# Tail of the expert loop: the last step, the accumulator drain and the output path reworked into column halves

A Trainium2 kernel in raw Bass, reviewed for correctness before it was run.

## The reference

~~~python
import numpy as np
import jax
import jax.numpy as jnp
def _softmax(x, axis=-1):
    return jax.nn.softmax(x, axis=axis)
def _gelu(x):
    return jax.nn.gelu(x, approximate=True)
def _silu(x):
    return jax.nn.silu(x)
def _sigmoid(x):
    return jax.nn.sigmoid(x)
def _layernorm(x, axis=-1, eps=1e-05):
    m = jnp.mean(x, axis=axis, keepdims=True)
    v = jnp.var(x, axis=axis, keepdims=True)
    return (x - m) / jnp.sqrt(v + eps)
def _scatter_add(tgt, idx, src, axis=0):
    return tgt.at[idx].add(src)
def _segment_sum(src, seg, n):
    return jax.ops.segment_sum(src, seg, n)
kernel_name = 'mk_flamingo_gated_d1_seqx_r8_9b2ece'
def setup_inputs(seed: int=0):
    np.random.seed(seed)
    _w = jnp.asarray
    def _rec_inputs():
        import jax
        import jax.numpy as jnp
        _rk = jax.random.key(seed)
        x = -0.0003929 + 0.9999 * jax.random.normal(jax.random.fold_in(_rk, 1), (2, 512, 128), jnp.float32)
        _lenS = 512 - jax.random.randint(jax.random.fold_in(_rk, 7), (2,), 0, max(1, 512 // 4) + 1, jnp.int32)
        _lenS2 = 77 - jax.random.randint(jax.random.fold_in(_rk, 8), (2,), 0, max(1, 77 // 4) + 1, jnp.int32)
        _ctx_1024P = jax.random.normal(jax.random.fold_in(_rk, 11), (2, 16, 128), jnp.float32)
        _ctx_1024c = jax.random.dirichlet(jax.random.fold_in(_rk, 511), 0.3 * jnp.ones((16,), jnp.float32), (2, 77))
        _ctx_1024t = jnp.einsum('bsk,bkd->bsd', _ctx_1024c, _ctx_1024P)
        _ctx_1024t = _ctx_1024t * jax.lax.rsqrt(jnp.mean(jnp.square(_ctx_1024t)) + 1e-12) * 0.953939
        ctx_1024 = 2.81802e-05 + 1.00001 * (_ctx_1024t + 0.3 * jax.random.normal(jax.random.fold_in(_rk, 611), (2, 77, 128), jnp.float32))
        _g = jax.random.normal(jax.random.fold_in(_rk, 9001), (2, 1), jnp.float32)
        _g = jnp.sign(_g) * jnp.maximum(jnp.abs(_g), 1.0) + (_g == 0) * 1.0
        g_xattn = _g[0]
        g_ffn = _g[1]
        return (x, ctx_1024, g_xattn, g_ffn)
    x, ctx_1024, g_xattn, g_ffn = _rec_inputs()
    def _L0_xattn_setup():
        import jax, jax.numpy as jnp
        import numpy as np
        EMBED = 128
        B, I, J = (8, 256, 256)
        SCALE = EMBED ** (-0.5)
        key = jax.random.key(seed)
        ks = jax.random.split(key, 5)
        s = EMBED ** (-0.5)
        return {'q_in': jax.random.normal(ks[0], (B, I, EMBED), dtype=jnp.float32), 'k_v': jax.random.normal(ks[1], (B, J, EMBED), dtype=jnp.float32), 'Wq': jax.random.normal(ks[2], (EMBED, EMBED), dtype=jnp.float32) * s, 'bq': jnp.zeros((EMBED,), dtype=jnp.float32), 'Wk': jax.random.normal(ks[3], (EMBED, EMBED), dtype=jnp.float32) * s, 'bk': jnp.zeros((EMBED,), dtype=jnp.float32), 'Wv': jax.random.normal(ks[4], (EMBED, EMBED), dtype=jnp.float32) * s, 'bv': jnp.zeros((EMBED,), dtype=jnp.float32)}
    _L0_xattn_all = _L0_xattn_setup()
    _L0_xattn_in = {k: v for k, v in _L0_xattn_all.items() if k in ('Wq', 'bq', 'Wk', 'bk', 'Wv', 'bv')}
    del _L0_xattn_all
    def _L0_ffn_setup():
        import jax, jax.numpy as jnp
        import numpy as np
        TOP_K = 2
        key = jax.random.key(seed)
        k1, k2, k3, k4 = jax.random.split(key, 4)
        B, T, D, H, E = (2, 256, 128, 256, 8)
        x = jax.random.normal(k1, (B, T, D), dtype=jnp.float32)
        w12 = jax.random.normal(k2, (E, 2 * H, D), dtype=jnp.float32) * D ** (-0.5)
        w3 = jax.random.normal(k3, (E, D, H), dtype=jnp.float32) * H ** (-0.5)
        gate_w = jax.random.normal(k4, (E, D), dtype=jnp.float32) * D ** (-0.5)
        return {'x': x, 'w12': w12, 'w3': w3, 'gate_w': gate_w}
    _L0_ffn_all = _L0_ffn_setup()
    _L0_ffn_in = {k: v for k, v in _L0_ffn_all.items() if k in ('w12', 'w3', 'gate_w')}
    del _L0_ffn_all
    return {'x': x, 'ctx_1024': ctx_1024, 'g_xattn': g_xattn, 'g_ffn': g_ffn, 'L0_xattn_Wq': _L0_xattn_in['Wq'], 'L0_xattn_bq': _L0_xattn_in['bq'], 'L0_xattn_Wk': _L0_xattn_in['Wk'], 'L0_xattn_bk': _L0_xattn_in['bk'], 'L0_xattn_Wv': _L0_xattn_in['Wv'], 'L0_xattn_bv': _L0_xattn_in['bv'], 'L0_ffn_w12': _L0_ffn_in['w12'], 'L0_ffn_w3': _L0_ffn_in['w3'], 'L0_ffn_gate_w': _L0_ffn_in['gate_w']}
def reference(x, ctx_1024, g_xattn, g_ffn, L0_xattn_Wq, L0_xattn_bq, L0_xattn_Wk, L0_xattn_bk, L0_xattn_Wv, L0_xattn_bv, L0_ffn_w12, L0_ffn_w3, L0_ffn_gate_w):
    import jax
    import jax.numpy as jnp
    def _L0_xattn_ref(q_in, k_v, Wq, bq, Wk, bk, Wv, bv):
        import jax, jax.numpy as jnp
        import numpy as np
        EMBED = 128
        B, I, J = (8, 256, 256)
        SCALE = EMBED ** (-0.5)
        q = q_in @ Wq + bq
        k = k_v @ Wk + bk
        v = k_v @ Wv + bv
        sim = jnp.einsum('bid,bjd->bij', q, k) * SCALE
        attn = jax.nn.softmax(sim, axis=-1)
        out = jnp.einsum('bij,bjd->bid', attn, v)
        return out
    def _L0_ffn_ref(x, w12, w3, gate_w):
        import jax, jax.numpy as jnp
        import numpy as np
        TOP_K = 2
        E = gate_w.shape[0]
        H = w3.shape[-1]
        scores = jnp.einsum('btd,ed->bte', x, gate_w)
        topk_scores, topk_idx = jax.lax.top_k(scores, TOP_K)
        topk_probs = jax.nn.softmax(topk_scores, axis=-1)
        total_probs = jnp.sum(jax.nn.one_hot(topk_idx, E, dtype=topk_probs.dtype) * topk_probs[..., None], axis=-2)
        h12 = jnp.einsum('btd,ehd->bteh', x, w12)
        h1, h2 = (h12[..., :H], h12[..., H:])
        hidden = jax.nn.silu(h1) * h2
        expert_out = jnp.einsum('bteh,edh->bted', hidden, w3)
        y = jnp.sum(total_probs[..., None] * expert_out, axis=-2)
        return y
    x = x + jnp.tanh(g_xattn[0]) * _L0_xattn_ref(_layernorm(x, axis=-1), ctx_1024, L0_xattn_Wq, L0_xattn_bq, L0_xattn_Wk, L0_xattn_bk, L0_xattn_Wv, L0_xattn_bv)
    x = x + jnp.tanh(g_ffn[0]) * _L0_ffn_ref(_layernorm(x, axis=-1), L0_ffn_w12, L0_ffn_w3, L0_ffn_gate_w)
    return x
_drawn_inputs = setup_inputs
def setup_inputs(seed=0):
    import zlib
    import numpy as np
    out = dict(_drawn_inputs(seed))
    spreads = {'L0_xattn_bq': (0.0, 0.1), 'L0_xattn_bk': (0.0, 0.1), 'L0_xattn_bv': (0.0, 0.1)}
    factors = {}
    for name, (base, spread) in spreads.items():
        noise = np.random.default_rng([zlib.crc32(name.encode()), seed]).standard_normal(out[name].shape)
        drawn = base * np.exp(spread * noise) if base else spread * noise
        out[name] = jnp.asarray(drawn.astype(out[name].dtype))
    for name, factor in factors.items():
        out[name] = (out[name] * factor).astype(out[name].dtype)
    return out
~~~

## The kernel before

This version passed the check below.

~~~python
import concourse.bass as bass
from concourse import mybir
from contextlib import ExitStack
F32 = mybir.dt.float32
F32R = mybir.dt.float32r
BF16 = mybir.dt.bfloat16
U32 = mybir.dt.uint32
ALU = mybir.AluOpType
ACT = mybir.ActivationFunctionType
AX = mybir.AxisListType
P = 128
B = 2
T = 4
TOK = P * T
D = 128
J = 77
E = 8
HALVES = 2 * E
WCOL = 3 * P
EPS = 1e-5
SCALE = float(D) ** -0.5
C_WQT, C_WK, C_WV, C_GATE = 0, D, 2 * D, 3 * D
C_BQ = C_GATE + E
C_BK = C_BQ + 1
C_GX = C_BK + 1
C_GF = C_GX + 1
C_BV = C_GF + 1
C_CTX = C_BV + D
PARAMS = C_CTX + B * J
PER = 8
TURNS = 2 * HALVES // PER
SLOTS = 4
LAG = 3
AHEAD = 3
def build(nc, x, params, weights, out):
    x_rows = x.rearrange("b (p i) d -> b p i d", i=T)
    out_rows = out.rearrange("b (p i) d -> b p i d", i=T)
    with ExitStack() as ctx:
        def sb(name, shape, dt=F32):
            return ctx.enter_context(nc.sbuf_tensor(name, shape, dt))
        def bank(name):
            return ctx.enter_context(nc.psum_tensor(name, [P, 512], F32))
        def sem(name):
            return ctx.enter_context(nc.semaphore(name))
        par = sb("par", [P, PARAMS])
        w_raw = sb("w_raw", [P, HALVES + AHEAD, WCOL])
        w12_hi = sb("w12_hi", [P, SLOTS, 2 * P], F32R)
        w12_lo = sb("w12_lo", [P, SLOTS, 2 * P], F32R)
        w3_hi = sb("w3_hi", [P, SLOTS, P], F32R)
        w3_lo = sb("w3_lo", [P, SLOTS, P], F32R)
        x_in = sb("x_in", [P, B, T, D])
        ident = sb("ident", [P, P])
        ident16 = sb("ident16", [P, P], BF16)
        zeros_r = sb("zeros_r", [P, TOK], F32R)
        minus_half = sb("minus_half", [P, T])
        table_load = sb("table_load", [P, T])
        number = sb("number", [P, T, 2, E])
        pick = sb("pick", [P, E, P], BF16)
        gates = sb("gates", [P, 2])
        half_gate = sb("half_gate", [P, 2])
        gate_hi = sb("gate_hi", [P, E], F32R)
        gate_lo = sb("gate_lo", [P, E], F32R)
        wq_stats = sb("wq_stats", [P, 6])
        wq_mean = sb("wq_mean", [P, 2])
        wq_centred = sb("wq_centred", [P, D])
        k_col = sb("k_col", [P, B * J])
        a_col = sb("a_col", [P, B * J])
        c_all = sb("c_all", [P, B, J])
        v_row = sb("v_row", [J, B, D])
        stats = sb("stats", [P, 2 * B, T, 6])
        moments = sb("moments", [P, 2 * B, T, 2])
        var_eps = sb("var_eps", [P, 2 * B, T])
        rstd = sb("rstd", [P, 2 * B, T])
        x_col = sb("x_col", [P, B, TOK])
        sim = sb("sim", [P, B, T, J])
        top = sb("top", [P, B, T])
        shifted = sb("shifted", [P, B, T, J])
        e_row = sb("e_row", [P, B, T, J])
        e_sum = sb("e_sum", [P, B, T])
        e_scale = sb("e_scale", [P, B, T])
        e_inv = sb("e_inv", [P, B, T])
        e_col = sb("e_col", [J, B, TOK])
        x2 = sb("x2", [P, B, T, D])
        x2_n = sb("x2_n", [P, B, T, D])
        x2_hi = sb("x2_hi", [P, B, TOK], F32R)
        x2_lo = sb("x2_lo", [P, B, TOK], F32R)
        sc = sb("sc", [P, B, T, E])
        best = sb("best", [P, B, T, E])
        which = sb("which", [P, B, T, E], U32)
        hot = sb("hot", [P, B, T, 2, E])
        diff = sb("diff", [P, B, T])
        half_tanh = sb("half_tanh", [P, B, T])
        p12 = sb("p12", [P, B, T, 2])
        pr = sb("pr", [P, B, T, 2, E])
        prob = sb("prob", [P, B, T, E])
        rest = sb("rest", [P, B, T, E])
        prob16 = sb("prob16", [P, B, T, 3, E], BF16)
        prob_col = sb("prob_col", [P, B, TOK], BF16)
        silu = sb("silu", [P, SLOTS, TOK])
        glu = sb("glu", [P, SLOTS, TOK])
        hid = sb("hid", [P, SLOTS, TOK])
        hid_hi = sb("hid_hi", [P, SLOTS, TOK], F32R)
        hid_lo = sb("hid_lo", [P, SLOTS, TOK], F32R)
        y_col = sb("y_col", [P, B, TOK])
        y_out = sb("y_out", [P, B, T, D])
        H1 = [bank("H1a"), bank("H1b")]
        H2 = [bank("H2a"), bank("H2b")]
        PB = [bank("PBa"), bank("PBb")]
        Y = [bank("Ya"), bank("Yb")]
        def tiles(b_, n=D):
            return b_[:, 0:T * n].rearrange("p (i n) -> p i n", n=n)
        ps_k, ps_a, ps_c, ps_v = Y[0], Y[1], PB[0], PB[1]
        ps_x, ps_sim, ps_e = H1, H2, PB
        ps_o, ps_x2, ps_gate, ps_prob = Y, Y, Y, Y
        ps_fin = [H1[0], H2[0]]
        s_x = [sem("x_landed0"), sem("x_landed1")]
        s_par = sem("params_landed")
        s_w = [sem(f"weights_landed{q}") for q in range(4)]
        s_out = sem("out_written")
        s_const = sem("pool_consts")
        s_zeros = sem("zeros_ready")
        s_gates = sem("gates_ready")
        s_wq, s_kps, s_k = sem("wq_centred_ready"), sem("k_psum"), sem("k_ready")
        s_acv_ps, s_ac, s_v = sem("acv_psum"), sem("a_c_ready"), sem("v_ready")
        s_chain = sem("vector_chain")
        s_var, s_rstd = sem("variance_ready"), sem("rstd_ready")
        s_xt, s_xc = sem("x_transposed_psum"), sem("x_columns_ready")
        s_sim, s_shift, s_exp = sem("sim_psum"), sem("shifted_ready"), sem("exp_ready")
        s_et, s_ec, s_o = sem("exp_transposed_psum"), sem("exp_columns_ready"), sem("attended_psum")
        s_xn = sem("x2_normed_ready")
        s_x2t, s_xhi, s_xlo = sem("x2_transposed_psum"), sem("x2_hi_ready"), sem("x2_lo_ready")
        s_sc, s_diff, s_gap = sem("gate_scores_psum"), sem("score_gap_ready"), sem("gap_tanh_ready")
        s_hot, s_pool_chain = sem("one_hot_ready"), sem("pool_chain")
        s_p16, s_pt, s_pc = sem("probs_ready"), sem("probs_transposed_psum"), sem("prob_columns_ready")
        s_h1, s_h2, s_pb = sem("h1_psum"), sem("h2_psum"), sem("probs_spread_psum")
        s_silu, s_glu, s_hid = sem("silu_ready"), sem("glu_ready"), sem("hidden_ready")
        s_hhi, s_hlo, s_y = sem("hidden_hi_ready"), sem("hidden_lo_ready"), sem("y_added")
        s_w12hi, s_w12lo = sem("w12_hi_ready"), sem("w12_lo_ready")
        s_w3hi, s_w3lo = sem("w3_hi_ready"), sem("w3_lo_ready")
        s_yc, s_yt, s_fin = sem("y_columns_ready"), sem("y_transposed_psum"), sem("result_ready")
        def later(n, at_least):
            return not isinstance(n, int) or n >= at_least
        block = ctx.enter_context(nc.Block())
        @block.sync
        def _(sp):
            sp.dma_start(x_in[:, 0], x_rows[0]).then_inc(s_x[0], 16)
            sp.dma_start(x_in[:, 1], x_rows[1]).then_inc(s_x[1], 16)
            for q in range(4):
                sp.dma_start(w_raw[:, 4 * q:4 * q + 4], weights[:, 4 * q:4 * q + 4]).then_inc(s_w[q], 16)
            for b in range(B):
                sp.wait_ge(s_fin, b + 1)
                sp.dma_start(out_rows[b], y_out[:, b]).then_inc(s_out, 16)
            sp.wait_ge(s_out, 16 * B)
        @block.gpsimd
        def _(pool):
            pool.memset(ident[:], 0.0).then_inc(s_const, 1)
            pool.memset(minus_half[:], -0.5).then_inc(s_const, 1)
            pool.wait_ge(s_const, 2)
            pool.affine_select(out=ident[:], in_=ident[:], compare_op=ALU.not_equal, fill=1.0, base=0,
                               pattern=[[-1, P]], channel_multiplier=1).then_inc(s_const, 1)
            def power(k):
                pool.wait_ge(s_var, k + 1)
                pool.tensor_tensor(out=rstd[:, k], in0=var_eps[:, k], in1=minus_half[:], op=ALU.pow).then_inc(s_rstd, 1)
            power(0)
            power(1)
            pool.memset(ident16[:], 0.0).then_inc(s_const, 1)
            pool.memset(pick[:].rearrange("p e m -> p (e m)").bitcast(F32), 0.0).then_inc(s_const, 1)
            pool.iota(number[:], pattern=[[0, T], [0, 2], [1, E]], base=0, channel_multiplier=0,
                      allow_small_or_imprecise_dtypes=True).then_inc(s_const, 1)
            pool.wait_ge(s_const, 6)
            pool.affine_select(out=ident16[:], in_=ident16[:], compare_op=ALU.not_equal, fill=1.0, base=0,
                               pattern=[[-1, P]], channel_multiplier=1).then_inc(s_const, 1)
            for part in range(3):
                if part:
                    pool.wait_ge(s_const, 7 + part)
                pool.affine_select(out=pick[:], in_=pick[:], compare_op=ALU.not_equal, fill=1.0,
                                   base=-E * part, pattern=[[-1, E], [0, P]], channel_multiplier=1).then_inc(s_const, 1)
            pool.memset(w_raw[:, HALVES:HALVES + AHEAD], 0.0).then_inc(s_const, 1)
            power(2)
            power(3)
            pool_links = [0]
            def pool_chain(*instructions):
                for instruction in instructions:
                    pool_links[0] += 1
                    instruction.then_inc(s_pool_chain, 1)
                pool.wait_ge(s_pool_chain, pool_links[0])
            def probabilities(b):
                pool.wait_ge(s_hot, b + 1)
                pool.wait_ge(s_gap, b + 1)
                pool_chain(*[pool.tensor_scalar(p12[:, b, :, r], half_tanh[:, b], half_gate[:, 1 - r:2 - r],
                                                half_gate[:, 0:1], ALU.mult, ALU.add) for r in range(2)])
                pool_chain(pool.tensor_tensor(out=pr[:, b], in0=hot[:, b],
                                              in1=p12[:, b].unsqueeze(3).broadcast_to([P, T, 2, E]), op=ALU.mult))
                pool_chain(pool.tensor_tensor(out=prob[:, b], in0=pr[:, b, :, 0], in1=pr[:, b, :, 1], op=ALU.add))
                pool_chain(pool.tensor_copy(prob16[:, b, :, 0], prob[:, b]))
                pool_chain(pool.tensor_tensor(out=rest[:, b], in0=prob[:, b], in1=prob16[:, b, :, 0], op=ALU.subtract))
                pool_chain(pool.tensor_copy(prob16[:, b, :, 1], rest[:, b]))
                pool.tensor_tensor(out=prob16[:, b, :, 2], in0=rest[:, b], in1=prob16[:, b, :, 1],
                                   op=ALU.subtract).then_inc(s_p16, 1)
            def low_part(n, k):
                pool.wait_ge(s_hhi, n + 1)
                if later(n, SLOTS):
                    pool.wait_ge(s_y, n - SLOTS + 1)
                pool.tensor_tensor(out=hid_lo[:, k], in0=hid[:, k], in1=hid_hi[:, k],
                                   op=ALU.subtract).then_inc(s_hlo, 1)
            probabilities(0)
            probabilities(1)
            for n in range(PER):
                low_part(n, n % SLOTS)
            with pool.Fori(1, TURNS) as turn:
                for n in range(PER):
                    low_part(turn * PER + n, n % SLOTS)
        @block.scalar
        def _(act):
            act.dma_start(par[:], params).then_inc(s_par, 16)
            act.wait_ge(s_par, 16)
            act.activation(gates[:], par[:, C_GX:C_GX + 2], ACT.Tanh).then_inc(s_gates, 1)
            def x_columns(b):
                act.wait_ge(s_xt, b + 1)
                act.activation(x_col[:, b], ps_x[b][:], ACT.Copy).then_inc(s_xc, 1)
            def exps(b):
                act.wait_ge(s_shift, b + 1)
                act.activation(e_row[:, b], shifted[:, b], ACT.Exp, scale=SCALE).then_inc(s_exp, 1)
            def exp_columns(b):
                act.wait_ge(s_et, b + 1)
                act.activation(e_col[:, b], ps_e[b][0:J, :], ACT.Copy).then_inc(s_ec, 1)
            def x2_high(b):
                act.wait_ge(s_x2t, b + 1)
                act.activation(x2_hi[:, b], ps_x2[b][:], ACT.Copy).then_inc(s_xhi, 1)
            def gap(b):
                act.wait_ge(s_diff, b + 1)
                act.activation(half_tanh[:, b], diff[:, b], ACT.Tanh, scale=0.5).then_inc(s_gap, 1)
            def w12_high(h, k):
                act.activation(w12_hi[:, k], w_raw[:, h, 0:2 * P], ACT.Copy).then_inc(s_w12hi, 1)
            def w3_high(h, k):
                act.activation(w3_hi[:, k], w_raw[:, h, 2 * P:3 * P], ACT.Copy).then_inc(s_w3hi, 1)
            def silu_step(n, k):
                act.wait_ge(s_h1, n + 1)
                if later(n, SLOTS):
                    act.wait_ge(s_glu, n - SLOTS + 1)
                act.activation(silu[:, k], H1[k % 2][:], ACT.Silu).then_inc(s_silu, 1)
            def hidden_high(n, k):
                act.wait_ge(s_hid, n + 1)
                if later(n, SLOTS):
                    act.wait_ge(s_y, n - SLOTS + 1)
                act.activation(hid_hi[:, k], hid[:, k], ACT.Copy).then_inc(s_hhi, 1)
            x_columns(0)
            act.wait_ge(s_kps, 1)
            act.activation(k_col[:], ps_k[:, 0:B * J], ACT.Identity, bias=par[:, C_BK:C_BK + 1]).then_inc(s_k, 1)
            act.wait_ge(s_acv_ps, 1)
            act.activation(a_col[:], ps_a[:, 0:B * J], ACT.Copy).then_inc(s_ac, 1)
            act.activation(c_all[:].rearrange("p b j -> p (b j)"), ps_c[:, 0:B * J], ACT.Copy).then_inc(s_ac, 1)
            x_columns(1)
            act.wait_ge(s_w[0], 16)
            w12_high(0, 0)
            exps(0)
            w12_high(1, 1)
            exps(1)
            exp_columns(0)
            w12_high(2, 2)
            exp_columns(1)
            act.wait_ge(s_const, 2)
            act.activation(table_load[:], minus_half[:], ACT.Silu)
            w12_high(AHEAD, AHEAD)
            for h in range(SLOTS):
                w3_high(h, h)
            x2_high(0)
            for q in range(1, 4):
                act.wait_ge(s_w[q], 16)
            act.wait_ge(s_const, 11)
            def first_turn():
                silu_step(0, 0)
                x2_high(1)
                gap(0)
                silu_step(1, 1)
                silu_step(2, 2)
                gap(1)
                silu_step(3, 3)
                hidden_high(0, 0)
                for n in range(SLOTS, PER):
                    silu_step(n, n % SLOTS)
                    hidden_high(n - 3, (n - 3) % SLOTS)
                    if n >= SLOTS + 1:
                        act.wait_ge(s_h2, n)
                        w12_high(n - 1, n - SLOTS - 1)
                hidden_high(PER - 3, (PER - 3) % SLOTS)
                hidden_high(PER - 2, (PER - 2) % SLOTS)
            def turn_of_steps(n0, h0):
                for n in range(PER):
                    silu_step(n0 + n, n % SLOTS)
                    hidden_high(n0 + n - 1, (n - 1) % SLOTS)
                    if n == 0:
                        act.wait_ge(s_h2, n0)
                        w12_high(h0 + AHEAD, AHEAD)
                    if n < SLOTS:
                        act.wait_ge(s_y, n0 + n - SLOTS + 1)
                        w3_high(h0 + n, n)
                    if n >= SLOTS + 1:
                        act.wait_ge(s_h2, n0 + n)
                        w12_high(h0 + n - 1, n - SLOTS - 1)
            first_turn()
            with act.Fori(1, TURNS) as turn:
                turn_of_steps(turn * PER, turn * (PER // 2))
            hidden_high(2 * HALVES - 1, (2 * HALVES - 1) % SLOTS)
            for b in range(B):
                act.wait_ge(s_y, 2 * HALVES - SLOTS * (B - 1 - b))
                act.activation(y_col[:, b], Y[b][:], ACT.Copy).then_inc(s_yc, 1)
        @block.vector
        def _(dve):
            links = [0]
            def note(instruction):
                links[0] += 1
                instruction.then_inc(s_chain, 1)
            def all_noted():
                dve.wait_ge(s_chain, links[0])
            def chain(instruction):
                note(instruction)
                all_noted()
            dve.memset(prob_col[:].rearrange("p b n -> p (b n)").bitcast(F32), 0.0).then_inc(s_zeros, 1)
            dve.memset(zeros_r[:].bitcast(F32), 0.0).then_inc(s_zeros, 1)
            def row_stats(k, rows):
                for i in range(T):
                    note(dve.bn_stats(stats[:, k, i], rows[:, i]))
                all_noted()
                for i in range(T):
                    note(dve.bn_aggr(moments[:, k, i], stats[:, k, i]))
                all_noted()
                dve.tensor_scalar_add(var_eps[:, k], moments[:, k, :, 1], EPS).then_inc(s_var, 1)
            def softmax_shift(b):
                dve.wait_ge(s_sim, b + 1)
                dve.wait_ge(s_rstd, b + 1)
                for i in range(T):
                    note(dve.scalar_tensor_tensor(out=sim[:, b, i], in0=tiles(ps_sim[b], J)[:, i],
                                                  scalar=rstd[:, b, i:i + 1], in1=c_all[:, b], op0=ALU.mult, op1=ALU.add))
                all_noted()
                chain(dve.reduce_max(top[:, b], sim[:, b], AX.X))
                dve.tensor_tensor(shifted[:, b], sim[:, b], top[:, b].unsqueeze(2).broadcast_to([P, T, J]),
                                  ALU.subtract).then_inc(s_shift, 1)
            def softmax_scale(b):
                dve.wait_ge(s_exp, b + 1)
                chain(dve.reduce_sum(e_sum[:, b], e_row[:, b], AX.X))
                chain(dve.reciprocal(e_inv[:, b], e_sum[:, b]))
                chain(dve.tensor_scalar(e_scale[:, b], e_inv[:, b], gates[:, 0:1], None, ALU.mult))
            def residual(b):
                dve.wait_ge(s_o, b + 1)
                for i in range(T):
                    note(dve.scalar_tensor_tensor(out=x2[:, b, i], in0=tiles(ps_o[b])[:, i], scalar=e_scale[:, b, i:i + 1],
                                                  in1=x_in[:, b, i], op0=ALU.mult, op1=ALU.add))
                all_noted()
            def normalise(b):
                dve.wait_ge(s_rstd, B + b + 1)
                for i in range(T):
                    last = dve.tensor_scalar(x2_n[:, b, i], x2[:, b, i], moments[:, B + b, i, 0:1],
                                             rstd[:, B + b, i:i + 1], ALU.subtract, ALU.mult)
                last.then_inc(s_xn, 1)
            def x2_low(b):
                dve.wait_ge(s_xhi, b + 1)
                dve.tensor_tensor(x2_lo[:, b], ps_x2[b][:], x2_hi[:, b].bitcast(F32), ALU.subtract).then_inc(s_xlo, 1)
            def best_two(b):
                dve.wait_ge(s_sc, b + 1)
                chain(dve.tensor_copy(sc[:, b], tiles(ps_gate[b], E)))
                for i in range(T):
                    note(dve.max(best[:, b, i], sc[:, b, i]))
                all_noted()
                for i in range(T):
                    note(dve.max_index(which[:, b, i], best[:, b, i], sc[:, b, i]))
                dve.tensor_tensor(diff[:, b], best[:, b, :, 1], best[:, b, :, 0], ALU.subtract).then_inc(s_diff, 1)
                all_noted()
                dve.tensor_tensor(hot[:, b], number[:], which[:, b, :, 0:2].unsqueeze(3).broadcast_to([P, T, 2, E]),
                                  ALU.is_equal).then_inc(s_hot, 1)
            def prob_columns(b):
                dve.wait_ge(s_pt, b + 1)
                dve.tensor_copy(prob_col[0:3 * E, b], ps_prob[b][0:3 * E, 0:TOK // 2].bitcast(BF16)).then_inc(s_pc, 1)
            def w12_low(h, k):
                dve.wait_ge(s_w12hi, h + 1)
                dve.tensor_tensor(w12_lo[:, k], w_raw[:, h, 0:2 * P], w12_hi[:, k].bitcast(F32), ALU.subtract).then_inc(s_w12lo, 1)
            def w3_low(h, k):
                dve.wait_ge(s_w3hi, h + 1)
                dve.tensor_tensor(w3_lo[:, k], w_raw[:, h, 2 * P:3 * P], w3_hi[:, k].bitcast(F32), ALU.subtract).then_inc(s_w3lo, 1)
            dve.wait_ge(s_x[0], 16)
            row_stats(0, x_in[:, 0])
            dve.wait_ge(s_par, 16)
            chain(dve.bn_stats(wq_stats[:], par[:, C_WQT:C_WQT + D]))
            chain(dve.bn_aggr(wq_mean[:], wq_stats[:]))
            dve.tensor_scalar(wq_centred[:], par[:, C_WQT:C_WQT + D], wq_mean[:, 0:1], None, ALU.subtract).then_inc(s_wq, 1)
            dve.wait_ge(s_x[1], 16)
            row_stats(1, x_in[:, 1])
            note(dve.tensor_copy(gate_hi[:], par[:, C_GATE:C_GATE + E]))
            dve.wait_ge(s_gates, 1)
            note(dve.tensor_scalar(half_gate[:, 0:1], gates[:, 1:2], 0.5, None, ALU.mult))
            note(dve.tensor_scalar(half_gate[:, 1:2], gates[:, 1:2], -0.5, None, ALU.mult))
            all_noted()
            note(dve.tensor_tensor(gate_lo[:], par[:, C_GATE:C_GATE + E], gate_hi[:].bitcast(F32), ALU.subtract))
            dve.wait_ge(s_acv_ps, 1)
            for b in range(B):
                last = dve.tensor_tensor(v_row[:, b], ps_v[0:J, b * D:(b + 1) * D], par[0:J, C_BV:C_BV + D], ALU.add)
            last.then_inc(s_v, 1)
            dve.wait_ge(s_ac, 2)
            softmax_shift(0)
            softmax_shift(1)
            softmax_scale(0)
            softmax_scale(1)
            for h in range(AHEAD):
                w12_low(h, h)
            residual(0)
            row_stats(B, x2[:, 0])
            residual(1)
            normalise(0)
            row_stats(B + 1, x2[:, 1])
            x2_low(0)
            normalise(1)
            w12_low(AHEAD, AHEAD)
            for h in range(SLOTS):
                w3_low(h, h)
            dve.wait_ge(s_const, 6)
            best_two(0)
            def glu_step(n, k):
                dve.wait_ge(s_silu, n + 1)
                dve.wait_ge(s_h2, n + 1)
                dve.tensor_tensor(glu[:, k], silu[:, k], H2[k % 2][:], ALU.mult).then_inc(s_glu, 1)
            def hidden_step(n, k, s):
                dve.wait_ge(s_glu, n + 1)
                dve.wait_ge(s_pb, s + 1)
                if later(n, SLOTS):
                    dve.wait_ge(s_hlo, n - SLOTS + 1)
                dve.tensor_tensor(hid[:, k], glu[:, k], PB[k // 2][:], ALU.mult).then_inc(s_hid, 1)
            def first_turn():
                x2_low(1)
                for n in range(PER + 1):
                    if n < PER:
                        glu_step(n, n % SLOTS)
                    if n == 1:
                        best_two(1)
                        prob_columns(0)
                    if n >= 2:
                        hidden_step(n - 2, (n - 2) % SLOTS, (n - 2) // 2)
                    if n == 4:
                        prob_columns(1)
                    if SLOTS + 1 <= n < PER:
                        w12_low(n - 1, n - SLOTS - 1)
                hidden_step(PER - 1, (PER - 1) % SLOTS, (PER - 1) // 2)
            def turn_of_steps(n0, h0):
                for n in range(PER):
                    glu_step(n0 + n, n % SLOTS)
                    hidden_step(n0 + n, n % SLOTS, h0 + n // 2)
                    if n == 0:
                        w12_low(h0 + AHEAD, AHEAD)
                    if n < SLOTS:
                        w3_low(h0 + n, n)
                    if n >= SLOTS + 1:
                        w12_low(h0 + n - 1, n - SLOTS - 1)
            first_turn()
            with dve.Fori(1, TURNS) as turn:
                turn_of_steps(turn * PER, turn * (PER // 2))
            for b in range(B):
                dve.wait_ge(s_yt, b + 1)
                dve.tensor_tensor(y_out[:, b], x2[:, b], tiles(ps_fin[b]), ALU.add).then_inc(s_fin, 1)
        @block.tensor
        def _(pe):
            def x_transposes(b):
                pe.wait_ge(s_x[b], 16)
                for i in range(T):
                    last = pe.transpose(tiles(ps_x[b])[:, i], x_in[:, b, i], ident[:])
                last.then_inc(s_xt, 1)
            def scores(b):
                pe.wait_ge(s_xc, b + 1)
                for i in range(T):
                    last = pe.matmul(tiles(ps_sim[b], J)[:, i], x_col[:, b, i * P:(i + 1) * P],
                                     a_col[:, b * J:(b + 1) * J], start=True, stop=True)
                last.then_inc(s_sim, 1)
            def exp_transposes(b):
                pe.wait_ge(s_exp, b + 1)
                for i in range(T):
                    last = pe.transpose(tiles(ps_e[b])[0:J, i], e_row[:, b, i], ident[:])
                last.then_inc(s_et, 1)
            def attend(b):
                pe.wait_ge(s_ec, b + 1)
                for i in range(T):
                    last = pe.matmul(tiles(ps_o[b])[:, i], e_col[:, b, i * P:(i + 1) * P], v_row[:, b], start=True, stop=True)
                last.then_inc(s_o, 1)
            def x2_transposes(b):
                pe.wait_ge(s_xn, b + 1)
                for i in range(T):
                    last = pe.transpose(tiles(ps_x2[b])[:, i], x2_n[:, b, i], ident[:])
                last.then_inc(s_x2t, 1)
            def gate_scores(b):
                pe.wait_ge(s_xlo, b + 1)
                for i in range(T):
                    gate = tiles(ps_gate[b], E)[:, i]
                    cols = slice(i * P, (i + 1) * P)
                    pe.matmul(gate, x2_hi[:, b, cols], gate_hi[:], start=True, stop=False)
                    pe.matmul(gate, x2_hi[:, b, cols], gate_lo[:], start=False, stop=False)
                    last = pe.matmul(gate, x2_lo[:, b, cols], gate_hi[:], start=False, stop=True)
                last.then_inc(s_sc, 1)
            def prob_transposes(b):
                pe.wait_ge(s_p16, b + 1)
                for i in range(T):
                    last = pe.transpose(ps_prob[b][0:3 * E, i * P // 2:(i + 1) * P // 2].bitcast(BF16),
                                        prob16[:, b, i].rearrange("p a e -> p (a e)"), ident16[:])
                last.then_inc(s_pt, 1)
            def y_zero(b):
                pe.wait_ge(s_pc, b + 1)
                pe.matmul(Y[b][:], zeros_r[:, 0:P], zeros_r[:], start=True, stop=False, skip_group_check=True)
            pe.wait_ge(s_const, 3)
            x_transposes(0)
            pe.wait_ge(s_par, 16)
            ctx_col = par[:, C_CTX:C_CTX + B * J]
            pe.matmul(ps_k[:, 0:B * J], par[:, C_WK:C_WK + D], ctx_col, start=True, stop=True).then_inc(s_kps, 1)
            for b in range(B):
                pe.matmul(ps_v[0:J, b * D:(b + 1) * D], ctx_col[:, b * J:(b + 1) * J], par[:, C_WV:C_WV + D],
                          start=True, stop=True)
            pe.wait_ge(s_k, 1)
            pe.wait_ge(s_wq, 1)
            pe.matmul(ps_a[:, 0:B * J], wq_centred[:], k_col[:], start=True, stop=True)
            pe.matmul(ps_c[:, 0:B * J], par[:, C_BQ:C_BQ + 1].broadcast_to([P, P]), k_col[:],
                      start=True, stop=True).then_inc(s_acv_ps, 1)
            x_transposes(1)
            pe.wait_ge(s_ac, 2)
            scores(0)
            scores(1)
            pe.wait_ge(s_v, 1)
            exp_transposes(0)
            exp_transposes(1)
            attend(0)
            attend(1)
            def up(n, h, k, b):
                if b == 0:
                    pe.wait_ge(s_w12lo, h + 1)
                if later(n, 2):
                    pe.wait_ge(s_glu, n - 1)
                for part, (bank_, ready) in enumerate(((H1[k % 2], s_h1), (H2[k % 2], s_h2))):
                    cols = slice(part * P, (part + 1) * P)
                    pe.matmul(bank_[:], w12_hi[:, k, cols], x2_hi[:, b], start=True, stop=False)
                    pe.matmul(bank_[:], w12_hi[:, k, cols], x2_lo[:, b], start=False, stop=False)
                    pe.matmul(bank_[:], w12_lo[:, k, cols], x2_hi[:, b], start=False, stop=True).then_inc(ready, 1)
            def spread(n, e, s, b):
                if later(n, SLOTS):
                    pe.wait_ge(s_hid, n - 2)
                pe.matmul(PB[s][:], pick[:, e], prob_col[:, b], start=True, stop=True).then_inc(s_pb, 1)
            def down(n, h, k, b):
                pe.wait_ge(s_hlo, n + 1)
                if b == 0:
                    pe.wait_ge(s_w3lo, h + 1)
                pe.matmul(Y[b][:], w3_hi[:, k], hid_hi[:, k], start=False, stop=False, skip_group_check=True)
                pe.matmul(Y[b][:], w3_hi[:, k], hid_lo[:, k], start=False, stop=False, skip_group_check=True)
                pe.matmul(Y[b][:], w3_lo[:, k], hid_hi[:, k], start=False, stop=True,
                          skip_group_check=True).then_inc(s_y, 1)
            def first_turn():
                pe.wait_ge(s_w12lo, 1)
                pe.wait_ge(s_xhi, 1)
                for part, bank_ in enumerate((H1[0], H2[0])):
                    cols = slice(part * P, (part + 1) * P)
                    pe.matmul(bank_[:], w12_hi[:, 0, cols], x2_hi[:, 0], start=True, stop=False)
                    pe.matmul(bank_[:], w12_lo[:, 0, cols], x2_hi[:, 0], start=False, stop=False)
                gate_scores(0)
                for part, (bank_, ready) in enumerate(((H1[0], s_h1), (H2[0], s_h2))):
                    pe.matmul(bank_[:], w12_hi[:, 0, part * P:(part + 1) * P], x2_lo[:, 0],
                              start=False, stop=True).then_inc(ready, 1)
                x2_transposes(1)
                up(1, 1, 1, 0)
                gate_scores(1)
                up(2, 2, 2, 0)
                prob_transposes(0)
                up(3, 3, 3, 0)
                y_zero(0)
                spread(0, 0, 0, 0)
                spread(2, 1, 1, 0)
                up(4, 0, 0, 1)
                prob_transposes(1)
                up(5, 1, 1, 1)
                down(0, 0, 0, 0)
                up(6, 2, 2, 1)
                down(1, 1, 1, 0)
                y_zero(1)
                spread(4, 0, 0, 1)
                up(7, 3, 3, 1)
                down(2, 2, 2, 0)
                spread(6, 1, 1, 1)
                down(3, 3, 3, 0)
                down(4, 0, 0, 1)
            def turn_of_steps(n0, h0, e0):
                for n in range(PER):
                    up(n0 + n, h0 + n % SLOTS, n % SLOTS, n // SLOTS)
                    if n % 2 == 0:
                        spread(n0 + n, e0 + n // 2 % 2, n // 2 % 2, n // SLOTS)
                    m = (n - LAG) % PER
                    down(n0 + (n - LAG), h0 + m % SLOTS, m % SLOTS, m // SLOTS)
            def keep_warm(passes):
                for _ in range(passes):
                    pe.matmul(H1[1][:], zeros_r[:, 0:P], zeros_r[:], start=True, stop=True)
            pe.wait_ge(s_zeros, 2)
            keep_warm(8)
            x2_transposes(0)
            keep_warm(3)
            pe.wait_ge(s_const, 10)
            first_turn()
            with pe.Fori(1, TURNS) as turn:
                turn_of_steps(turn * PER, turn * (PER // 2), turn * (PER // 4))
            def y_transposes(b):
                pe.wait_ge(s_yc, b + 1)
                for i in range(T):
                    last = pe.transpose(tiles(ps_fin[b])[:, i], y_col[:, b, i * P:(i + 1) * P], ident[:])
                last.then_inc(s_yt, 1)
            for n in range(2 * HALVES - LAG, 2 * HALVES):
                down(n, HALVES - 2 * HALVES + n, n % SLOTS, 1)
                if n == 2 * HALVES - 2:
                    pe.wait_ge(s_glu, 2 * HALVES - 1)
                    y_transposes(0)
            y_transposes(1)
def kernel(x, ctx_1024, g_xattn, g_ffn, L0_xattn_Wq, L0_xattn_bq, L0_xattn_Wk, L0_xattn_bk, L0_xattn_Wv,
           L0_xattn_bv, L0_ffn_w12, L0_ffn_w3, L0_ffn_gate_w):
    import numpy as np
    import concourse.bacc as bacc
    from concourse.bass_utils import run_bass_kernel_spmd
    columns = [
        np.transpose(L0_xattn_Wq), L0_xattn_Wk, L0_xattn_Wv, np.transpose(L0_ffn_gate_w),
        np.reshape(L0_xattn_bq, (D, 1)), np.reshape(L0_xattn_bk, (D, 1)),
        np.broadcast_to(np.reshape(g_xattn, (1, 1)), (D, 1)), np.broadcast_to(np.reshape(g_ffn, (1, 1)), (D, 1)),
        np.broadcast_to(np.reshape(L0_xattn_bv, (1, D)), (D, D)),
        np.reshape(np.transpose(ctx_1024, (2, 0, 1)), (D, B * J)),
    ]
    w12 = np.reshape(L0_ffn_w12, (E, 2, 2, P, D))
    w12 = np.transpose(w12, (4, 0, 2, 1, 3))
    w3 = np.transpose(np.reshape(L0_ffn_w3, (E, D, 2, P)), (3, 0, 2, 1))
    weights = np.concatenate([np.reshape(w12, (P, HALVES, 2 * P)), np.reshape(w3, (P, HALVES, P))], axis=2)
    arrays = {
        "x": np.ascontiguousarray(x),
        "params": np.ascontiguousarray(np.concatenate(columns, axis=1)),
        "weights": np.ascontiguousarray(weights),
    }
    nc = bacc.Bacc("TRN2", target_bir_lowering=False, num_devices=1)
    aps = [nc.dram_tensor(name, a.shape, mybir.dt.from_np(a.dtype), kind="ExternalInput").ap()
           for name, a in arrays.items()]
    out = nc.dram_tensor("out", (B, TOK, D), F32, kind="ExternalOutput").ap()
    build(nc, *aps, out)
    result = run_bass_kernel_spmd(nc, [arrays], core_ids=[0])
    return result.results[0]["out"]
~~~

## The change

The change shortens the serial tail after the main loop. The last of the 32 steps is cut into two 256-column halves, and its low part moves from GpSimd to the faster VectorE. The two halves can then flow through ScalarE, VectorE, TensorE, the final transposes and the output DMA as a pipeline. Batch 0's accumulator is drained before the last step's high part, so its transposes and store overlap the remaining work.

~~~diff
--- before.py
+++ after.py
@@ -27,12 +27,16 @@
 C_BV = C_GF + 1
 C_CTX = C_BV + D
 PARAMS = C_CTX + B * J
 PER = 8
-TURNS = 2 * HALVES // PER
 SLOTS = 4
+STEPS = 2 * HALVES
+TURNS = STEPS // PER
 LAG = 3
 AHEAD = 3
+LAST = (STEPS - 1) % SLOTS
+HALF_COLS = [slice(0, TOK // 2), slice(TOK // 2, TOK)]
+HALF_TILES = [slice(0, T // 2), slice(T // 2, T)]
 def build(nc, x, params, weights, out):
     x_rows = x.rearrange("b (p i) d -> b p i d", i=T)
     out_rows = out.rearrange("b (p i) d -> b p i d", i=T)
     with ExitStack() as ctx:
@@ -111,9 +115,9 @@
             return b_[:, 0:T * n].rearrange("p (i n) -> p i n", n=n)
         ps_k, ps_a, ps_c, ps_v = Y[0], Y[1], PB[0], PB[1]
         ps_x, ps_sim, ps_e = H1, H2, PB
         ps_o, ps_x2, ps_gate, ps_prob = Y, Y, Y, Y
-        ps_fin = [H1[0], H2[0]]
+        ps_fin = [H1[0], H2[0], H1[1]]
         s_x = [sem("x_landed0"), sem("x_landed1")]
         s_par = sem("params_landed")
         s_w = [sem(f"weights_landed{q}") for q in range(4)]
         s_out = sem("out_written")
@@ -134,8 +138,9 @@
         s_p16, s_pt, s_pc = sem("probs_ready"), sem("probs_transposed_psum"), sem("prob_columns_ready")
         s_h1, s_h2, s_pb = sem("h1_psum"), sem("h2_psum"), sem("probs_spread_psum")
         s_silu, s_glu, s_hid = sem("silu_ready"), sem("glu_ready"), sem("hidden_ready")
         s_hhi, s_hlo, s_y = sem("hidden_hi_ready"), sem("hidden_lo_ready"), sem("y_added")
+        s_last_lo = sem("last_hidden_lo_ready")
         s_w12hi, s_w12lo = sem("w12_hi_ready"), sem("w12_lo_ready")
         s_w3hi, s_w3lo = sem("w3_hi_ready"), sem("w3_lo_ready")
         s_yc, s_yt, s_fin = sem("y_columns_ready"), sem("y_transposed_psum"), sem("result_ready")
         def later(n, at_least):
@@ -146,12 +151,14 @@
             sp.dma_start(x_in[:, 0], x_rows[0]).then_inc(s_x[0], 16)
             sp.dma_start(x_in[:, 1], x_rows[1]).then_inc(s_x[1], 16)
             for q in range(4):
                 sp.dma_start(w_raw[:, 4 * q:4 * q + 4], weights[:, 4 * q:4 * q + 4]).then_inc(s_w[q], 16)
-            for b in range(B):
-                sp.wait_ge(s_fin, b + 1)
-                sp.dma_start(out_rows[b], y_out[:, b]).then_inc(s_out, 16)
-            sp.wait_ge(s_out, 16 * B)
+            sp.wait_ge(s_fin, 1)
+            sp.dma_start(out_rows[0], y_out[:, 0]).then_inc(s_out, 16)
+            for half, rows in enumerate(HALF_TILES):
+                sp.wait_ge(s_fin, 2 + half)
+                sp.dma_start(out_rows[1][:, rows], y_out[:, 1, rows]).then_inc(s_out, 16)
+            sp.wait_ge(s_out, 16 * 3)
         @block.gpsimd
         def _(pool):
             pool.memset(ident[:], 0.0).then_inc(s_const, 1)
             pool.memset(minus_half[:], -0.5).then_inc(s_const, 1)
@@ -204,12 +211,12 @@
                 pool.tensor_tensor(out=hid_lo[:, k], in0=hid[:, k], in1=hid_hi[:, k],
                                    op=ALU.subtract).then_inc(s_hlo, 1)
             probabilities(0)
             probabilities(1)
-            for n in range(PER):
+            for n in range(PER - 1):
                 low_part(n, n % SLOTS)
             with pool.Fori(1, TURNS) as turn:
-                for n in range(PER):
+                for n in range(-1, PER - 1):
                     low_part(turn * PER + n, n % SLOTS)
         @block.scalar
         def _(act):
             act.dma_start(par[:], params).then_inc(s_par, 16)
@@ -300,12 +307,16 @@
                         w12_high(h0 + n - 1, n - SLOTS - 1)
             first_turn()
             with act.Fori(1, TURNS) as turn:
                 turn_of_steps(turn * PER, turn * (PER // 2))
-            hidden_high(2 * HALVES - 1, (2 * HALVES - 1) % SLOTS)
-            for b in range(B):
-                act.wait_ge(s_y, 2 * HALVES - SLOTS * (B - 1 - b))
-                act.activation(y_col[:, b], Y[b][:], ACT.Copy).then_inc(s_yc, 1)
+            act.wait_ge(s_y, STEPS - SLOTS)
+            act.activation(y_col[:, 0], Y[0][:], ACT.Copy).then_inc(s_yc, 1)
+            act.wait_ge(s_hid, STEPS)
+            for cols in HALF_COLS:
+                act.activation(hid_hi[:, LAST, cols], hid[:, LAST, cols], ACT.Copy).then_inc(s_hhi, 1)
+            for half, cols in enumerate(HALF_COLS):
+                act.wait_ge(s_y, STEPS + half)
+                act.activation(y_col[:, 1, cols], Y[1][:, cols], ACT.Copy).then_inc(s_yc, 1)
         @block.vector
         def _(dve):
             links = [0]
             def note(instruction):
@@ -451,11 +462,20 @@
                         w12_low(h0 + n - 1, n - SLOTS - 1)
             first_turn()
             with dve.Fori(1, TURNS) as turn:
                 turn_of_steps(turn * PER, turn * (PER // 2))
-            for b in range(B):
-                dve.wait_ge(s_yt, b + 1)
-                dve.tensor_tensor(y_out[:, b], x2[:, b], tiles(ps_fin[b]), ALU.add).then_inc(s_fin, 1)
+            for half, cols in enumerate(HALF_COLS):
+                dve.wait_ge(s_hhi, STEPS + half)
+                if half == 0:
+                    dve.wait_ge(s_y, STEPS - SLOTS)
+                dve.tensor_tensor(hid_lo[:, LAST, cols], hid[:, LAST, cols], hid_hi[:, LAST, cols].bitcast(F32),
+                                  ALU.subtract).then_inc(s_last_lo, 1)
+            dve.wait_ge(s_yt, 1)
+            dve.tensor_tensor(y_out[:, 0], x2[:, 0], tiles(ps_fin[0]), ALU.add).then_inc(s_fin, 1)
+            for half, rows in enumerate(HALF_TILES):
+                dve.wait_ge(s_yt, 2 + half)
+                dve.tensor_tensor(y_out[:, 1, rows], x2[:, 1, rows], tiles(ps_fin[1 + half])[:, rows],
+                                  ALU.add).then_inc(s_fin, 1)
         @block.tensor
         def _(pe):
             def x_transposes(b):
                 pe.wait_ge(s_x[b], 16)
@@ -595,19 +615,27 @@
             pe.wait_ge(s_const, 10)
             first_turn()
             with pe.Fori(1, TURNS) as turn:
                 turn_of_steps(turn * PER, turn * (PER // 2), turn * (PER // 4))
-            def y_transposes(b):
-                pe.wait_ge(s_yc, b + 1)
-                for i in range(T):
-                    last = pe.transpose(tiles(ps_fin[b])[:, i], y_col[:, b, i * P:(i + 1) * P], ident[:])
+            def y_transposes(k, b, rows):
+                pe.wait_ge(s_yc, k + 1)
+                for i in range(rows.start, rows.stop):
+                    last = pe.transpose(tiles(ps_fin[k])[:, i], y_col[:, b, i * P:(i + 1) * P], ident[:])
                 last.then_inc(s_yt, 1)
-            for n in range(2 * HALVES - LAG, 2 * HALVES):
-                down(n, HALVES - 2 * HALVES + n, n % SLOTS, 1)
-                if n == 2 * HALVES - 2:
-                    pe.wait_ge(s_glu, 2 * HALVES - 1)
-                    y_transposes(0)
-            y_transposes(1)
+            for n in range(STEPS - LAG, STEPS - 1):
+                down(n, HALVES - STEPS + n, n % SLOTS, 1)
+            pe.wait_ge(s_glu, STEPS)
+            y_transposes(0, 0, slice(0, T))
+            for half, cols in enumerate(HALF_COLS):
+                pe.wait_ge(s_last_lo, half + 1)
+                pe.wait_ge(s_w3lo, HALVES)
+                for w3, hidden in ((w3_hi, hid_hi), (w3_hi, hid_lo)):
+                    pe.matmul(Y[1][:, cols], w3[:, LAST], hidden[:, LAST, cols], start=False, stop=False,
+                              skip_group_check=True)
+                pe.matmul(Y[1][:, cols], w3_lo[:, LAST], hid_hi[:, LAST, cols], start=False, stop=True,
+                          skip_group_check=True).then_inc(s_y, 1)
+            for half, rows in enumerate(HALF_TILES):
+                y_transposes(1 + half, 1, rows)
 def kernel(x, ctx_1024, g_xattn, g_ffn, L0_xattn_Wq, L0_xattn_bq, L0_xattn_Wk, L0_xattn_bk, L0_xattn_Wv,
            L0_xattn_bv, L0_ffn_w12, L0_ffn_w3, L0_ffn_gate_w):
     import numpy as np
     import concourse.bacc as bacc
~~~

## The check

The check is the build for the chip, then a run in the instruction-level simulator with its race detector on. The run must end, and the outputs must be finite and agree with the reference within bounds. The ways it can end:

A. it passes
B. a data race: two accesses to the same memory (SBUF, PSUM or DRAM) that nothing orders, a PSUM bank conflict among them
C. a semaphore race: a wait that different increments can meet, or an increment or clear that is not ordered with a wait and can change what the wait sees
D. deadlock or hang: instructions wait on each other for ever, whether the build finds the cycle, the simulator stops, or the run times out
E. NaN or inf turns up in an output or on the way
F. wrong values: finite, but they differ from the reference by more than the check allows
G. a read of memory that was never written or still holds another tile's data, or an access out of bounds
H. the build refuses the kernel: no space, an operand or instruction that the hardware rules do not allow, or a check of the builder such as low-precision accumulation
I. the chip stops the program with an error

## The review, before the run

**Counts.** `STEPS` = 32, `LAST` = 3, `TURNS` = 4.
- GpSimd now runs steps 0..6, then `range(-1, PER - 1)` for turns 1..3, which gives steps 7..30. `s_hlo` ends at 31. The last remaining `down` is n = 30 and waits for 31. Slot `-1 % 4` = 3 is right for steps 7, 15 and 23.
- `s_hhi` gets 31 increments from `hidden_high(0..30)`, then 32 and 33 from the halves. VectorE waits for `STEPS + half`, which is 32 and 33.
- `s_y` gets 31 from whole steps, then 32 and 33. ScalarE waits for 28, 32 and 33.
- `s_yc`, `s_yt` and `s_fin` each reach 3 and are waited for in order. `s_out` is waited for only at its full 48.
- Each of these semaphores apart from the DMA one is incremented by one engine. `s_last_lo` keeps VectorE off GpSimd's `s_hlo`.

**Slot 3 reuse.**
- ScalarE passes `act.wait_ge(s_y, STEPS - SLOTS)` before it rewrites `hid_hi[:, LAST]`. Value 28 means `down(27)` has finished with the slot, and GpSimd's `low_part(27)` finished before that.
- VectorE takes the same wait before writing `hid_lo[:, LAST]`.
- `hid` slot 3 is rewritten only after `s_hlo` reaches 28. VectorE's re-read of its own `hid` is ordered through ScalarE (`s_hid`, then `s_hhi`).
- The weights are `w3` slot 3, half 15, with `s_w3lo` at 16, which the 4 + 3·4 low parts reach.

**Final transposes.** `ps_fin` uses H1[0], H2[0] and H1[1]. `pe.wait_ge(s_glu, STEPS)` shows that steps 30 and 31 have left all three banks. VectorE can read half 0 from H2[0] while TensorE writes half 1 into H1[1], because the banks differ. Tiles 0..1 and 2..3 match the column halves and the DMA rows.

**Deadlock.** ScalarE's wait for `s_y` ≥ 28 is met by `down(27)`, which needs nothing from ScalarE after its loop. VectorE raises `s_hid` to 32 inside its loop before waiting on `s_hhi`. TensorE's wait for `s_yc` ≥ 1 needs only that early drain. No cycle appears.

**Numerics and operands.** The three split products are kept and accumulate with `start=False` on the bank opened by `y_zero(1)`. The F32R output and the `bitcast(F32)` input match `x2_low`. All bytes that are read have been written.

**Least trusted place: bank Y[1].** Each `bank` is `[P, 512]` fp32, exactly one 2 KiB PSUM bank. TensorE finishes half 0 with `.then_inc(s_y, 1)`, taking it to 32. ScalarE then passes `act.wait_ge(s_y, STEPS + half)` and reads `Y[1][:, 0:256]`.

TensorE meanwhile goes on to half 1 and writes `Y[1][:, 256:512]`. Its only fresh wait there is `pe.wait_ge(s_last_lo, half + 1)`, at 2. That comes from VectorE's second subtract, which depends on ScalarE's second `hid_hi` copy. That copy precedes the `y_col` read in ScalarE's program. So nothing makes half 1's matmuls wait for ScalarE's read of half 0.

The columns are disjoint, but bank and partitions are the same. The Trainium skill's PSUM page says a TensorE write and a ScalarE read of one bank and quadrant collide even at disjoint columns.

The overlap is also likely in time. ScalarE's 256-column read costs about (172 + 256) / 1.2 ≈ 357 ns. By then VectorE's second half is about ready, so three 256-column matmuls run under that read. The old tail copied `Y[1]` only after its last matmul. Everywhere else checked in the older code, a bank is drained before it is written again.

The remaining escape is a detector that compares bytes only and would accept the disjoint columns.

A 0.21, B 0.71, C 0.02, D 0.02, E 0.005, F 0.01, G 0.01, H 0.01, I 0.005.

Forecast: B.

## The result

The version failed with a data race.

~~~text
PsumBankConflict: PSUM bank conflict (core 0): Activation READ(Yb) and the earlier PE WRITE(Yb) both use PSUM bank 7, partitions 0-31, and nothing orders them: the earlier instruction is PE instruction #401 and engine Activation is only synchronized with PE instructions through #398. Two engines may not access one 2048-byte PSUM bank within the same 32-partition quadrant at the same time, reads included and whether or not their bytes overlap (here partitions 0-127 on PE and 0-127 on Activation): the bank is one single-ported RAM per partition and the hardware does not arbitrate. On trn2 the NEFF runs to completion and NRT reports TRAINIUM_NC_ERROR_TYPE_PSUM_COLLISION (NRT_EXEC_COMPLETED_WITH_ERR, code 1004), a colliding read can return corrupted data and a colliding Activation or DVE write is mostly dropped; measured for every pairing of a PE write, an Activation read or write and a DVE read or write in one block, clean across quadrants and across banks. Order the two with a semaphore wait, or put them on different banks. (neuron-cc's scheduler fences such pairs, in a pass concourse does not run; Tile serializes the accesses to each PSUM bank.)
Prior Instruction I-1268 :  PE Matmult out=[dt.float32@Yb_set+256:[[512, 128], [1, 256]]] in=[dt.float32r@hid_hi_set+1792:[[2048, 128], [1, 256]], dt.float32r@w3_lo_set+384:[[512, 128], [1, 128]]] start_tensor_calc=False stop_tensor_calc=True tile_size=(128, 128) tile_position=(0, 0)  update:S[y_added]++1
Current Instruction I-463 : ACT Activation wait:S[y_added]>=32 out=[dt.float32@y_col_set+512:[[1024, 128], [1, 256]]] in=[dt.float32@Yb_set:[[512, 128], [1, 256]], 0, 1, 0] func=ActivationFunctionType.Copy  update:S[y_columns_ready]++1
~~~

## The repair

A later version passed the same check. Against the failing version:

~~~diff
--- before.py
+++ after.py
@@ -313,8 +313,8 @@
             act.wait_ge(s_hid, STEPS)
             for cols in HALF_COLS:
                 act.activation(hid_hi[:, LAST, cols], hid[:, LAST, cols], ACT.Copy).then_inc(s_hhi, 1)
-            for half, cols in enumerate(HALF_COLS):
-                act.wait_ge(s_y, STEPS + half)
+            act.wait_ge(s_y, STEPS + 1)
+            for cols in HALF_COLS:
                 act.activation(y_col[:, 1, cols], Y[1][:, cols], ACT.Copy).then_inc(s_yc, 1)
         @block.vector
         def _(dve):
~~~

## Why

The fault is bank Y[1], which the tool calls Yb in PSUM bank 7. It is declared `[P, 512]` in fp32, so it is one 2 KiB bank. Its columns 0:256 and 256:512 are the two halves of `HALF_COLS`, so splitting by columns leaves both halves in the same bank and on the same 128 partitions.

TensorE handles the last step half by half. The third matmul of half 0 ends with `.then_inc(s_y, 1)` and takes `s_y` from 31 to 32. TensorE then goes on to half 1, which writes `Y[1][:, cols]` with columns 256:512 in three matmuls. The last of these takes `s_y` to 33.

ScalarE's first drain trip, half = 0, runs `act.wait_ge(s_y, STEPS + half)`, which is 32, and then reads `Y[1][:, cols]` with columns 0:256. That wait covers half 0's matmuls and nothing later.

The message agrees. The ACT instruction shows `wait:S[y_added]>=32` and reads `Yb_set` from offset 0. The PE instruction writes `Yb_set+256` from `w3_lo_set` with `stop_tensor_calc=True`, so it is half 1's third matmul. The distance from #398 to #401 is three, which fits #398 being half 0's last matmul and #401 half 1's last.

Nothing orders the pair from the other side either. Before half 1, TensorE waits for `s_last_lo` at 2 and for `s_w3lo` at `HALVES`. The first comes from VectorE's second subtract, which follows `s_hhi` at 33, raised by ScalarE's second `hid_hi` copy. That copy stands before the reads of `Y[1]` in ScalarE's program, so it says nothing about them. The other semaphore was satisfied by the weight splits inside the loop.

Half 1's matmuls and the read of half 0 can therefore run in either order or together. The tool happened to record the PE write as the earlier one.

The version before the change had no such pair. For b = 1 it waited for `2 * HALVES - SLOTS * (B - 1 - b)` = 32, and there 32 counted every `down`.

The repair replaces the wait inside the loop by one `act.wait_ge(s_y, STEPS + 1)` in front of it. The value 33 arrives only with half 1's last matmul. Both reads of Y[1] now follow every TensorE write to that bank, and after these TensorE writes only the `ps_fin` banks. This removes the unordered pair itself, so it is a cure and does not merely quiet the check.

It adds no cycle: everything that half 1's matmuls need from ScalarE, the `Y[0]` copy and the two `hid_hi` copies included, stands before the wait in ScalarE's program. The later version passed.

The change from `for half, cols in enumerate(HALF_COLS)` to `for cols in HALF_COLS` is only tidying, because `half` is no longer used. Keeping the copy in two pieces has nothing to do with the race. It still lets half 0's transposes start after the first copy. What is lost is the overlap of half 0's drain with half 1's matmuls; its cost in time was not run.

The message names only #401. Half 1's first two matmuls write the same columns and are unordered with the read by the same reasoning. The evidence does not show how far the two streams overlap in time.

## On a chip

It can do harm on a chip: the Trainium skill's PSUM page reports that a TensorE write overlapping a ScalarE read in one bank and quadrant raises `PSUM_COLLISION` (status 1004), even at disjoint columns, and that colliding reads mostly return wrong data. The tool message gives the same code and says that a colliding read can return corrupted data. This kernel was not run on a chip, so whether the two accesses would really coincide there is not settled.

## The review in hindsight

The review was right. The deciding step was to ask what holds back half 1's matmuls, rather than only what the reader waits for. It followed `s_last_lo` at 2 back to ScalarE's second `hid_hi` copy and noted that "That copy precedes the `y_col` read in ScalarE's program". That closed the only path by which the read could have been ordered before the write.

It also judged the pair by bank and quadrant instead of by columns. Its one escape, a detector "that compares bytes only", is ruled out by the message's words "reads included and whether or not their bytes overlap".

The review pictured the matmuls running under the read, while the tool names the PE write as the earlier access. That is no contradiction, since the accesses are unordered, but the forecast rested on the missing order and not on the timing estimate.

## What to carry to other kernels

When a drain of PSUM is split into column pieces to pipeline it, check whether the pieces share a bank. A semaphore that says piece 0 is finished does not by itself protect its reader from the writing engine's later writes of piece 1 into that bank. Ways to order or separate the two include waiting for the last write to the bank and putting the pieces in different banks. For each such reader, also trace what holds back the writer's next instruction.
